# A change to a kernel

A Trainium2 kernel in Tile for eight cores. Each change is traced through the code before it is run; then its result is given, and at the end why.

## The inputs

From the reference program:

~~~python
kernel_name = 'mk_conv_preact_d1_conv_nchw384_r2_1af4f1'
_drawn_inputs = setup_float32
def setup_float32(seed: int=0):
    np.random.seed(seed)
    _w = jnp.asarray
    def _rec_inputs():
        import jax
        import jax.numpy as jnp
        _gk = jax.random.key(0)
        x = -0.0003483 + 1 * jax.random.normal(jax.random.fold_in(_gk, 1), (16, 192, 48, 48), jnp.float32)
        return x
    x = _rec_inputs()
    def _L0_conv_setup():
        import jax, jax.numpy as jnp
        import numpy as np
        EPS = 1e-12
        key = jax.random.key(0)
        k1, k2, k3 = jax.random.split(key, 3)
        b, c, H, W = (16, 192, 48, 48)
        heads = 8
        x = jax.random.normal(k1, (b, c, H, W), dtype=jnp.float32)
        w_qkv = jax.random.normal(k2, (c, 3 * c), dtype=jnp.float32) / np.sqrt(c)
        temperature = jnp.ones((1, heads, 1, 1), dtype=jnp.float32)
        w_out = jax.random.normal(k3, (c, c), dtype=jnp.float32) / np.sqrt(c)
        b_out = jnp.zeros((c,), dtype=jnp.float32)
        return {'x': x, 'w_qkv': w_qkv, 'temperature': temperature, 'w_out': w_out, 'b_out': b_out}
    _L0_conv_all = _L0_conv_setup()
    _L0_conv_in = {k: v for k, v in _L0_conv_all.items() if k in ('w_qkv', 'temperature', 'w_out', 'b_out')}
    del _L0_conv_all
    return {'x': x, 'L0_conv_w_qkv': _L0_conv_in['w_qkv'], 'L0_conv_temperature': _L0_conv_in['temperature'], 'L0_conv_w_out': _L0_conv_in['w_out'], 'L0_conv_b_out': _L0_conv_in['b_out']}
def setup_float32(seed=0):
    import zlib
    import numpy as np
    out = dict(_drawn_inputs(seed))
    spreads = {'L0_conv_temperature': (1.0, 0.2), 'L0_conv_b_out': (0.0, 0.1)}
    factors = {}
    for name, (base, spread) in spreads.items():
        noise = np.random.default_rng([zlib.crc32(name.encode()), seed]).standard_normal(out[name].shape)
        drawn = base * np.exp(spread * noise) if base else spread * noise
        out[name] = jnp.asarray(drawn.astype(out[name].dtype))
    for name, factor in factors.items():
        out[name] = (out[name] * factor).astype(out[name].dtype)
    return out
def setup_inputs():
    return {k: jnp.asarray(v).astype(jnp.bfloat16) for k, v in setup_float32(0).items()}
~~~

## The kernel

This version passes the check below.

~~~python
import numpy as np
import ml_dtypes
from concourse import mybir
from concourse import bass
from concourse.masks import make_identity
from concourse.libnrt import (
    PhysicalAddress,
    get_dma_mask_from_physical,
    logical_to_physical_core_id,
)
BF = mybir.dt.bfloat16
F32 = mybir.dt.float32
ALU = mybir.AluOpType
ACTF = mybir.ActivationFunctionType
ENG = mybir.EngineType
AX = mybir.AxisListType
PSUM = bass.MemoryType.PSUM
NB = 2
N = 2304
CH = 96
NBLK = N // 128
CUTS = ((0, 320, 768, 1280, 1792, N), (0, 448, 1088, 1728, N))
NQ = N // 4
PIECES = ((0, 256), (256, NQ))
STEPS = ((0, 2), (2, 4), (4, 6), (6, 8), (8, 9))
FOUR = ((1,), (4, 5), (2, 3), (6, 7))
THREE = ((1,), (4, 5), (2, 3, 6, 7))
ONE = ((1, 2, 3, 4, 5, 6, 7),)
GROUPS = ((FOUR, FOUR, FOUR, THREE, THREE), (FOUR, THREE, THREE, ONE))
LSC = 2.0**24
BIG = 2.0**46
RMAX = 1e12 / 4096.0
ROWK = float(np.sqrt(N / 72.0))
def input_shard_spec():
    return {"x": (("core_a", "core_b", "hbm"), None, None, None)}
def _senders(arm):
    base = arm.logical - arm.logical % 8
    dst = logical_to_physical_core_id(base, arm.node_id_4)
    masks = {}
    for r in range(1, 8):
        src = logical_to_physical_core_id(base + r, arm.node_id_4)
        masks[r] = get_dma_mask_from_physical(src, dst)
    pa = PhysicalAddress.from_phys(dst, node_id=arm.node_id_4)
    return masks, dict(pid=pa.pnc, routing_id=pa.rid)
def _constants(nc):
    ident = np.eye(CH, dtype=np.float32)
    grp = np.arange(CH) // 6
    same = (grp[:, None] == grp[None, :]).astype(np.float32)
    f32 = np.zeros((128, 4 * CH), np.float32)
    f32[0:CH, 0:CH] = ident
    f32[0:CH, CH : 2 * CH] = same / 6.0
    f32[:, 2 * CH :] = (np.arange(128)[:, None] % 32 == np.arange(192)[None, :] // 6) / 6.0
    hsel = (np.arange(CH)[None, :] // 24 == np.arange(4)[:, None]).astype(np.float32)
    b16 = np.zeros((CH, 3 * CH + 386), np.float32)
    b16[:, 0:CH] = same
    b16[:, CH : 2 * CH] = same - 12.0 * ident
    b16[0, 2 * CH : 3 * CH] = 1.0
    b16[1:5, 2 * CH : 3 * CH] = hsel
    for t in range(2):
        b16[0, (3 + t) * CH : (4 + t) * CH] = -BIG
        b16[1:5, (3 + t) * CH : (4 + t) * CH] = BIG * hsel
    b16[0, 5 * CH :] = 2.0**-87
    bf = lambda a: np.ascontiguousarray(a).astype(ml_dtypes.bfloat16)
    return (
        nc.inline_tensor(np.ascontiguousarray(f32), name="tab_f32"),
        nc.inline_tensor(bf(b16), name="tab_b16"),
    )
def kernel(tc, ins, outs):
    nc = tc.nc
    x, wqkv, temp = ins["x"], ins["L0_conv_w_qkv"], ins["L0_conv_temperature"]
    wout, bout = ins["L0_conv_w_out"], ins["L0_conv_b_out"]
    xv = x.rearrange("b (t p) h w -> b p t (h w)", t=2)
    ov = outs[0].rearrange("(r b) (t p) h w -> b p r t (h w)", b=NB, t=2)
    tab_f, tab_b = _constants(nc)
    with (
        tc.sbuf_pool(name="cst", bufs=1) as cst,
        tc.sbuf_pool(name="big", bufs=1) as big,
        tc.sbuf_pool(name="wk", bufs=1) as wk,
        tc.tile_pool(name="ps", bufs=2, space=PSUM) as ps,
    ):
        recv = []
        for b in range(NB):
            for p in range(len(CUTS[b]) - 1):
                w = CUTS[b][p + 1] - CUTS[b][p]
                recv.append(
                    [big.tile([CH, len(g), 2, w], BF, name=f"recv{b}_{p}_{g[0]}") for g in GROUPS[b][p]]
                )
        flat = [t for row in recv for t in row]
        identb = cst.tile([CH, CH], BF, name="identb")
        make_identity(nc, identb[:])
        xall = [big.tile([CH, 2, N + 2], BF, name=f"x{b}") for b in range(NB)]
        xs = [t[:, :, 2 : N + 2] for t in xall]
        xq = big.tile([128, 6, NQ], BF, name="xq")
        xqv = x[0].rearrange("(c j) h w -> c j (h w)", j=6).rearrange("c j (g n) -> g c j n", g=4)
        for k, (a, e) in enumerate(PIECES):
            for g in range(4):
                (nc.sync, nc.scalar)[g % 2].dma_start(
                    out=xq[32 * g : 32 * (g + 1), :, a:e], in_=xqv[g, :, :, a:e]
                )
        nc.scalar.preload_act_table_set("natural_log_exp_and_others")
        tf = cst.tile([128, 4 * CH], F32, name="tf")
        nc.sync.dma_start(out=tf[:], in_=tab_f[:])
        tb = cst.tile([CH, 3 * CH + 386], BF, name="tb")
        nc.sync.dma_start(out=tb[:], in_=tab_b[:])
        nc.sync.dma_start(out=xs[1][:, :, 0:512], in_=xv[1, :, :, 0:512])
        wsb = cst.tile([CH, 2, 576], BF, name="wsb")
        nc.sync.dma_start(out=wsb[:], in_=wqkv.rearrange("(t p) j -> p t j", t=2))
        tmp = cst.tile([CH, 8], BF, name="tmp")
        bo = cst.tile([1, 192], BF, name="bo")
        with nc.allow_non_contiguous_dma(reason="eight values on every partition"):
            nc.scalar.dma_start(
                out=tmp[:], in_=temp.rearrange("a h c d -> a (h c d)").to_broadcast([CH, 8])
            )
        nc.scalar.dma_start(out=bo[:], in_=bout.rearrange("(a j) -> a j", a=1))
        nc.scalar.dma_start(out=xs[1][:, :, 512:1280], in_=xv[1, :, :, 512:1280])
        nc.sync.dma_start(out=xs[1][:, :, 1280:N], in_=xv[1, :, :, 1280:N])
        for a, e in ((0, 768), (768, N)):
            nc.sync.dma_start(out=xs[0][:, :, a:e], in_=xv[0, :, :, a:e])
        wo = cst.tile([CH, 2, 192], BF, name="wo")
        nc.sync.dma_start(out=wo[:], in_=wout.rearrange("(t p) j -> p t j", t=2))
        identf = tf[0:CH, 0:CH]
        bd = tf[0:CH, CH : 2 * CH]
        sel = tf[:, 2 * CH :]
        rowc = tb[:, 0 : 2 * CH].rearrange("p (k c) -> p k c", k=2)
        warm = cst.tile([128, 256], BF, name="warm")
        nc.vector.memset(warm[:], 0.0)
        xtq = big.tile([128, NBLK // 2, 193, 2], BF, name="xtq")
        nc.vector.memset(xtq[:, :, 192, :], 1.0)
        xt1 = big.tile([128, NBLK, 193], BF, name="xt1")
        xts = [None, xt1]
        ones = cst.tile([CH, CH], BF, name="ones")
        nc.gpsimd.memset(ones[:], 1.0)
        epsc = cst.tile([CH, 2], F32, name="epsc")
        nc.gpsimd.memset(epsc[:], 1e-5)
        res = [
            [
                big.tile([CH, 2, CUTS[b][p + 1] - CUTS[b][p]], BF, name=f"res{b}_{p}")
                for p in range(len(CUTS[b]) - 1)
            ]
            for b in range(NB)
        ]
        wvt = cst.tile([CH, 2, 192], BF, name="wvt")
        wkt = cst.tile([CH, 2, 192], BF, name="wkt")
        for i in range(2):
            nc.gpsimd.tensor_tensor(
                wkt[:, i].rearrange("p (h d) -> p h d", h=8),
                wsb[:, i, 192:384].rearrange("p (h d) -> p h d", h=8),
                tmp[:].rearrange("p (h a) -> p h a", a=1).to_broadcast([CH, 8, 24]),
                ALU.mult,
            )
        ga, gb = [None, None], [None, None]
        class Unit:
            def __init__(self, b, k, m):
                self.b, self.k, self.m = b, k, m
            def tr(self, tag="py"):
                self.pt = ps.tile([128, 2, 2, CH], BF, name="pt", tag=tag, bufs=2)
                for j in range(self.m):
                    for t in range(2):
                        nc.tensor.transpose(
                            self.pt[:, j, t, :],
                            xs[self.b][:, t, (self.k + j) * 128 : (self.k + j + 1) * 128],
                            identb[:],
                        )
            def ev(self, eng):
                dst = xts[self.b][:, self.k : self.k + self.m, 0:192]
                src = self.pt[:, 0 : self.m].rearrange("p m t c -> p m (t c)")
                if eng == "v":
                    nc.vector.tensor_copy(dst, src)
                else:
                    nc.scalar.copy(dst, src)
            def mm(self, lo=0, hi=2):
                b, xt = self.b, xts[self.b]
                if self.k == 0 and lo == 0:
                    ga[b] = ps.tile([CH, 193], F32, name="ga", tag="ga", bufs=1)
                    gb[b] = ps.tile([CH, 193], F32, name="gb", tag="gb", bufs=1)
                for j in range(self.k + lo, self.k + min(hi, self.m)):
                    sp = j == NBLK - 1
                    nc.tensor.matmul(
                        ga[b][:], lhsT=xt[:, j, 0:CH], rhs=xt[:, j], start=j == 0, stop=sp,
                        skip_group_check=True,
                    )
                    nc.tensor.matmul(
                        gb[b][:, CH:193], lhsT=xt[:, j, CH:192], rhs=xt[:, j, CH:193],
                        start=j == 0, stop=sp, skip_group_check=True,
                    )
        units = [[Unit(b, 2 * u, 2) for u in range(NBLK // 2)] for b in range(NB)]
        def dummy(k, w=128):
            wp = ps.tile([128, 256], F32, name="wp", tag="t", bufs=2)
            for _ in range(k):
                nc.tensor.matmul(
                    wp[:, 0:w], lhsT=warm[:, 0:128], rhs=warm[:, 0:w], start=True, stop=True
                )
        def pv_tr():
            pv[0] = ps.tile([CH, 2, 2, CH], BF, name="pv", tag="py", bufs=2)
            for t in range(2):
                for ct in range(2):
                    nc.tensor.transpose(
                        pv[0][:, t, ct, :],
                        wsb[:, ct, 384 + CH * t : 384 + CH * (t + 1)],
                        identb[:],
                    )
        def pv_ev():
            nc.vector.tensor_copy(wvt[:].rearrange("p t (c k) -> p t c k", c=2), pv[0][:])
        pv = [None]
        def chain(b, at):
            a, bb = ga[b], gb[b]
            sb = wk.tile([CH, 2], BF, name="sb")
            mv = wk.tile([CH, 2, 2], F32, name="mv")
            raw = wk.tile([CH, CH], F32, name="raw")
            so = ps.tile([CH, 2, 2], F32, name="so", tag="sm", bufs=2)
            if b == 0:
                for k in (2, 0, 1):
                    for t in range(2):
                        nc.tensor.matmul(
                            so[:, 1, t : t + 1], lhsT=sel[:, CH * t : CH * (t + 1)],
                            rhs=sqa[:, k : k + 1], start=k == 2 and t == 0, stop=False,
                            skip_group_check=True,
                        )
            else:
                nc.tensor.matmul(
                    so[:, 1], lhsT=bd, rhs=epsc[:], start=True, stop=False, skip_group_check=True
                )
            at("pre")
            for dst in (mv[:, 0], sb):
                nc.vector.tensor_scalar(dst[:, 0:1], a[:, 192:193], 1.0 / N, None, ALU.mult)
                nc.vector.tensor_scalar(dst[:, 1:2], bb[:, 192:193], 1.0 / N, None, ALU.mult)
            nc.scalar.copy(raw[:], a[:, CH:192])
            if b == 1:
                junk = wk.tile([CH, CH], BF, name="junk")
                for t, g in enumerate((a[:, 0:CH], bb[:, CH:192])):
                    nc.vector.scalar_tensor_tensor(
                        junk[:], g, 1.0 / N, identf, ALU.mult, ALU.mult,
                        accum_out=mv[:, 1, t : t + 1],
                    )
            rp = ps.tile([1, 2, 2, CH], F32, name="rp", tag="sm", bufs=2)
            for t in range(2):
                nc.tensor.matmul(
                    rp[:, :, t, :], lhsT=sb[:, t : t + 1], rhs=rowc, start=True, stop=True,
                    skip_group_check=True,
                )
            at("rp")
            for k in range(b + 1):
                nc.tensor.matmul(
                    so[:, k], lhsT=bd, rhs=mv[:, k], start=False, stop=k == b,
                    skip_group_check=True,
                )
            nc.tensor.matmul(
                bb[:, 0:CH], lhsT=raw[:], rhs=identf, start=False, stop=False,
                skip_group_check=True,
            )
            at("stats")
            rw = wk.tile([1, 2, 2, CH], BF, name="rw")
            nc.scalar.activation(rw[:], rp[:], ACTF.Copy, scale=ROWK)
            at("so")
            dv = wk.tile([CH, 2], F32, name="dv")
            mq = wk.tile([CH, 2], F32, name="mq")
            for t in range(2):
                nc.vector.tensor_scalar(
                    mq[:, t : t + 1], so[:, 0, t : t + 1], so[:, 0, t : t + 1],
                    so[:, 1, t : t + 1], ALU.mult, ALU.subtract,
                )
            nc.vector.tensor_scalar(xall[b][:, :, 1], so[:, 0, :], -1.0, None, ALU.mult)
            nc.scalar.activation(dv[:], mq[:], ACTF.Ln, scale=-1.0)
            nc.scalar.activation(dv[:], dv[:], ACTF.Exp, scale=-0.5)
            at("var")
            for k in range(2):
                ra, rb = rw[:, k], rw[:, 1 - k]
                nc.tensor.matmul(
                    a[:, 0:192], lhsT=ra[:, 0], rhs=rb.rearrange("p t c -> p (t c)"),
                    start=False, stop=k == 1, skip_group_check=True,
                )
                nc.tensor.matmul(
                    bb[:, 0:192], lhsT=ra[:, 1], rhs=rb.rearrange("p t c -> p (t c)"),
                    start=False, stop=k == 1, skip_group_check=True,
                )
            gs = wk.tile([CH, 2, 192], BF, name="gs")
            nc.vector.tensor_copy(gs[:, 0], a[:, 0:192])
            nc.scalar.copy(gs[:, 1], bb[:, 0:192])
            dw = wk.tile([CH, 2, 384], BF, name="dw")
            dk = wk.tile([CH, 2, 192], BF, name="dk")
            nc.vector.tensor_scalar(dw[:, 0, 192:384], wsb[:, 0, 192:384], dv[:, 0:1], None, ALU.mult)
            nc.scalar.mul(dw[:, 1, 192:384], wsb[:, 1, 192:384], dv[:, 1:2])
            for i in range(2):
                nc.vector.tensor_scalar(
                    dw[:, i, 0:192], wsb[:, i, 0:192], dv[:, i : i + 1], None, ALU.mult
                )
                (nc.vector if b else nc.gpsimd).tensor_scalar(
                    dk[:, i], wkt[:, i], dv[:, i : i + 1], None, ALU.mult
                )
            at("gs")
            tk = ps.tile([CH, 2, 192], F32, name="tk", tag="t", bufs=2)
            tps = [ps.tile([CH, 192], F32, name="tp", tag=g, bufs=2) for g in ("t", "sm")]
            for dst, c in (((tk[:, 0], tk[:, 1]), 192), (tps, 0)):
                for i in range(2):
                    for j in range(2):
                        nc.tensor.matmul(
                            dst[i][:], lhsT=gs[:, j, CH * i : CH * (i + 1)],
                            rhs=dw[:, j, c : c + 192], start=j == 0, stop=j == 1,
                            skip_group_check=True,
                        )
            sp = ps.tile([CH, 386], F32, name="sp", tag="sm", bufs=2)
            nc.tensor.matmul(
                sp[:], lhsT=tb[0:5, 2 * CH : 3 * CH], rhs=tb[0:5, 3 * CH :],
                start=True, stop=False, skip_group_check=True,
            )
            at("T")
            tq = wk.tile([CH, 2, 192], BF, name="tq")
            prk = wk.tile([CH, 2, 192], BF, name="prk")
            prq = wk.tile([CH, 2, 192], BF, name="prq")
            nc.vector.tensor_tensor(prk[:], tk[:], dw[:, :, 192:384], ALU.mult)
            for i in range(2):
                nc.scalar.copy(tq[:, i], tps[i][:])
                nc.vector.tensor_tensor(prq[:, i], tq[:, i], dw[:, i, 0:192], ALU.mult)
            at("pr")
            for i in range(2):
                for t in range(2):
                    nc.tensor.matmul(
                        sp[:, 384 + t : 385 + t],
                        lhsT=prk[:, i, CH * t : CH * (t + 1)], rhs=ones[:, 0:1],
                        start=False, stop=False, skip_group_check=True,
                    )
            for i in range(2):
                for t in range(2):
                    nc.tensor.matmul(
                        sp[:, CH * t : CH * (t + 1)],
                        lhsT=dk[:, i, CH * t : CH * (t + 1)],
                        rhs=tq[:, i, CH * t : CH * (t + 1)],
                        start=False, stop=False, skip_group_check=True,
                    )
            for i in range(2):
                nc.tensor.matmul(
                    sp[:, 192:384], lhsT=ones[:], rhs=prq[:, i],
                    start=False, stop=i == 1, skip_group_check=True,
                )
            at("norm")
            nr = wk.tile([CH, 194], F32, name="nr")
            nc.scalar.activation(nr[:], sp[:, 192:386], ACTF.Ln, scale=LSC)
            nc.scalar.activation(nr[:], nr[:], ACTF.Exp, scale=-0.5)
            nrk = wk.tile([CH, 2], F32, name="nrk")
            lo = wk.tile([CH, 2, CH], F32, name="lo")
            lj = wk.tile([CH, 2, CH], F32, name="lj")
            ng = wk.tile([CH, 2], F32, name="ng")
            ex = wk.tile([CH, 2, CH], BF, name="ex")
            sm = wk.tile([CH, 2], F32, name="smx")
            aa = wk.tile([CH, 2, CH], BF, name="aa")
            at("rn")
            nc.vector.tensor_scalar(nrk[:], nr[:, 192:194], RMAX, -(2.0**24), ALU.min, ALU.mult)
            for t in range(2):
                nc.vector.scalar_tensor_tensor(
                    lo[:, t], nr[:, CH * t : CH * (t + 1)], RMAX, sp[:, CH * t : CH * (t + 1)],
                    ALU.min, ALU.mult,
                )
            for t in range(2):
                nc.vector.tensor_scalar(
                    lj[:, t], lo[:, t], nrk[:, t : t + 1], None, ALU.mult, ALU.min,
                    accum_out=ng[:, t : t + 1],
                )
                nc.scalar.activation(
                    ex[:, t], lj[:, t], ACTF.Exp, scale=-1.0,
                    bias=ng[:, t : t + 1], accum_out=sm[:, t : t + 1],
                )
            at("exp")
            for t in range(2):
                nc.vector.reciprocal(sm[:, t : t + 1], sm[:, t : t + 1])
                nc.vector.tensor_scalar(aa[:, t], ex[:, t], sm[:, t : t + 1], None, ALU.mult)
            at("aa")
            ct = wk.tile([CH, 2, 192], BF, name="ct")
            ms = wk.tile([CH, 2, 192], BF, name="ms", bufs=2)
            cps = [ps.tile([CH, 192], F32, name="cp", tag="sm", bufs=2) for _ in range(2)]
            mps = [ps.tile([CH, 192], F32, name="mp", tag="t", bufs=2) for _ in range(2)]
            for t in range(2):
                nc.tensor.matmul(cps[t][:], lhsT=aa[:, t], rhs=wvt[:, t], start=True, stop=True)
                nc.scalar.copy(ct[:, t], cps[t][:])
            at("ct")
            for t in range(2):
                for i in range(2):
                    nc.tensor.matmul(
                        mps[i][:], lhsT=ct[:, t, CH * i : CH * (i + 1)], rhs=wo[:, t],
                        start=t == 0, stop=t == 1, skip_group_check=True,
                    )
            ys, bp = first(b)
            at("mp")
            nc.vector.tensor_scalar(ms[:, 0], mps[0][:], dv[:, 0:1], None, ALU.mult)
            nc.scalar.mul(ms[:, 1], mps[1][:], dv[:, 1:2])
            at("ms")
            bias = wk.tile([CH, 2], F32, name="bias", bufs=2)
            outp[b] = (ms, bias)
            n, w, lo, hi = span(b, 0, 0)
            for i in range(2):
                nc.tensor.matmul(
                    ys[0][:, 0 : w + 1], lhsT=ms[:, i, 0:CH], rhs=xall[b][:, i, 1 : w + 2],
                    start=False, stop=i == 1, skip_group_check=True,
                )
            for i in range(2):
                nc.tensor.matmul(
                    bp[:], lhsT=ms[:, i, CH:192], rhs=xall[b][:, i, 1:2],
                    start=False, stop=i == 1, skip_group_check=True,
                )
            for i in range(2):
                nc.tensor.matmul(
                    ys[1][:, 0:w], lhsT=ms[:, i, CH:192], rhs=xs[b][:, i, lo:hi],
                    start=False, stop=i == 1, skip_group_check=True,
                )
            nc.scalar.copy(bias[:, 1:2], bp[:])
            dst = res[b][0]
            nc.vector.scalar_tensor_tensor(
                dst[:, 0], ys[0][:, 1 : w + 1], ys[0][:, 0:1], xs[b][:, 0, lo:hi], ALU.add, ALU.add
            )
            nc.scalar.activation(dst[:, 1], ys[1][:, 0:w], ACTF.Identity, bias=bias[:, 1:2])
            nc.vector.tensor_copy(bias[:, 0:1], ys[0][:, 0:1])
            send(b, 0)
        sqa = cst.tile([128, len(PIECES) + 1], F32, name="sqa")
        nc.gpsimd.memset(sqa[:, len(PIECES) :], 1.5e-5)
        sqj = xt1[:].rearrange("p k c -> p (k c)")[:, 0 : 6 * NQ].rearrange("p (j n) -> p j n", j=6)
        def squares(p):
            lo, hi = PIECES[p]
            nc.scalar.activation(
                sqj[:, :, lo:hi], xq[:, :, lo:hi], ACTF.Square,
                scale=float(1.0 / np.sqrt(N)), accum_out=sqa[:, p : p + 1],
            )
        def spin(lo, hi):
            nc.vector.transpose(
                xtq[:].rearrange("p m c a -> p m (c a)")[:, lo:hi, 0:384].bitcast(F32).rearrange(
                    "p m (c j) -> p j m c", j=6
                ),
                xq[:, :, 64 * lo : 64 * hi].bitcast(F32),
            )
        def gram(lo, hi):
            for m in range(lo, hi):
                for k in range(2):
                    e = dict(
                        start=m == 0 and k == 0, stop=m == NBLK // 2 - 1 and k == 1,
                        skip_group_check=True,
                    )
                    nc.tensor.matmul(
                        ga[0][:], lhsT=xtq[:, m, 0:CH, k], rhs=xtq[:, m, :, k], **e
                    )
                    nc.tensor.matmul(
                        gb[0][:, CH:193], lhsT=xtq[:, m, CH:192, k], rhs=xtq[:, m, CH:193, k], **e
                    )
        outp = [None, None]
        def span(b, p, c):
            w = CUTS[b][p + 1] - CUTS[b][p]
            n = -(-w // 512)
            w //= n
            lo = CUTS[b][p] + c * w
            return n, w, lo, lo + w
        def part(b, ys, t, i, p, c):
            n, w, lo, hi = span(b, p, c)
            nc.tensor.matmul(
                ys[t][:, 0:w], lhsT=outp[b][0][:, i, CH * t : CH * (t + 1)],
                rhs=xs[b][:, i, lo:hi], start=i == 0, stop=i == 1,
            )
        def first(b):
            n, w, lo, hi = span(b, 0, 0)
            ys = [
                ps.tile([CH, 512], F32, name="y", tag=("py", "sm")[t], bufs=2) for t in range(2)
            ]
            bp = ps.tile([CH, 1], F32, name="bp", tag="sm", bufs=2)
            nc.tensor.matmul(
                ys[1][:, 0:w], lhsT=identb[:], rhs=xs[b][:, 1, lo:hi], start=True,
                stop=False, skip_group_check=True,
            )
            for t in range(2):
                nc.tensor.matmul(
                    (ys[0][:, 0:1], bp[:])[t], lhsT=bo[:, CH * t : CH * (t + 1)], rhs=ones[0:1, 0:1],
                    start=True, stop=False, skip_group_check=True,
                )
            return ys, bp
        def evac(b, p, c, ys, add, stage=None):
            n, w, lo, hi = span(b, p, c)
            bias = outp[b][1]
            dst = res[b][p][:, :, c * w : (c + 1) * w]
            if stage in (None, 1):
                nc.vector.scalar_tensor_tensor(
                    dst[:, 0], ys[0][:, 0:w], bias[:, 0:1], xs[b][:, 0, lo:hi], ALU.add, ALU.add
                )
            if stage in (None, 2):
                nc.scalar.activation(dst[:, 1], ys[1][:, 0:w], ACTF.Identity, bias=bias[:, 1:2])
            if stage in (None, 3):
                if add:
                    nc.vector.tensor_tensor(dst[:, 1], dst[:, 1], xs[b][:, 1, lo:hi], ALU.add)
                if c == n - 1:
                    send(b, p)
        def apply(b, p, c):
            ys = []
            for t in range(2):
                ys.append(ps.tile([CH, 512], F32, name="y", tag=("py", "t")[t], bufs=2))
                for i in range(2):
                    part(b, ys, t, i, p, c)
            evac(b, p, c, ys, True)
        def rows(ys, b, p, t):
            n, w, lo, hi = span(b, p, 0)
            if t:
                nc.tensor.matmul(
                    ys[1][:, 0:w], lhsT=identb[:], rhs=xs[b][:, 1, lo:hi], start=True, stop=False
                )
            for i in range(2):
                nc.tensor.matmul(
                    ys[t][:, 0:w], lhsT=outp[b][0][:, i, CH * t : CH * (t + 1)],
                    rhs=xs[b][:, i, lo:hi], start=i == 0 and t == 0, stop=i == 1,
                )
        def outs2():
            return [
                ps.tile([CH, 512], F32, name="y", tag=("py", "t")[t], bufs=2) for t in range(2)
            ]
        offs = [0]
        for row in recv:
            offs.append(offs[-1] + len(row))
        def slot(b, p):
            return b * (len(CUTS[0]) - 1) + p
        def send(b, p):
            s = slot(b, p)
            for arm in tc.SwitchCoreId([ENG.Pool], n=256):
                masks, to = _senders(arm)
                r = arm.logical % 8
                if r:
                    g, q = next((k, q) for k, q in enumerate(GROUPS[b][p]) if r in q)
                    cc.remote_dma(
                        recv[s][g][:, q.index(r)], res[b][p][:],
                        remote_sem=cc.sems[offs[s] + g], dma_engine_mask=masks[r], **to,
                    )
                elif s == 0:
                    cc.wait_entry_barrier(synchronizes=[])
        def drain(seq):
            keys = [(int(e[0]), int(e[2]), "OABCD".index(e[1]) - 1) for e in seq.split()]
            for arm in tc.SwitchCoreId([ENG.Pool, ENG.SP], n=256):
                masks, to = _senders(arm)
                if arm.logical % 8 == 0:
                    for b, p, g in keys:
                        s = slot(b, p)
                        lo, hi = CUTS[b][p], CUTS[b][p + 1]
                        if g < 0:
                            nc.sync.dma_start(out=ov[b][:, 0, :, lo:hi], in_=res[b][p][:])
                            continue
                        cc.wait_inc(
                            cc.sems[offs[s] + g],
                            sum(bin(masks[q]).count("1") for q in GROUPS[b][p][g]),
                            acquire=[recv[s][g][:]],
                        )
                        for k, r in enumerate(GROUPS[b][p][g]):
                            nc.sync.dma_start(out=ov[b][:, r, :, lo:hi], in_=recv[s][g][:, k])
        U = units[1]
        hooks0 = {
            "pre": lambda: U[0].tr(),
            "stats": lambda: U[1].tr(),
            "so": lambda: U[0].ev("a"),
            "var": lambda: U[1].ev("v"),
            "gs": lambda: (pv_tr(), dummy(7), pv_ev(), U[2].tr()),
            "T": lambda: U[0].mm(0, 1),
            "pr": lambda: U[2].ev("a"),
            "norm": lambda: (
                U[0].mm(1, 2), U[3].tr("t"), U[4].tr("t"), U[1].mm(), U[5].tr(), U[2].mm(),
                U[3].ev("v"),
            ),
            "rn": lambda: (U[5].ev("a"), U[3].mm(), U[6].tr()),
            "exp": lambda: (U[4].ev("v"), U[4].mm(), U[7].tr(), U[5].mm()),
            "aa": lambda: U[6].ev("v"),
            "ct": lambda: U[8].tr(),
            "mp": lambda: U[7].ev("v"),
            "ms": lambda: U[8].ev("v"),
        }
        late = []
        hooks1 = {
            "pre": lambda: (late.append(outs2()), rows(late[0], 0, 4, 0)),
            "rp": lambda: rows(late[0], 0, 4, 1),
            "so": lambda: evac(0, 4, 0, late[0], False),
            "gs": lambda: dummy(8),
            "T": lambda: dummy(8),
            "exp": lambda: dummy(16),
        }
        with tc.collective(
            replica_groups=[list(range(8))], shared_outs=[t[:] for t in flat],
            sems=offs[-1],
        ) as cc:
            with tc.manual_schedule(engines={ENG.PE, ENG.DVE, ENG.Activation, ENG.Pool, ENG.SP}):
                dummy(14, 256)
                ga[0] = ps.tile([CH, 193], F32, name="ga", tag="ga", bufs=1)
                gb[0] = ps.tile([CH, 193], F32, name="gb", tag="gb", bufs=1)
                for p in range(2):
                    squares(p)
                nc.gpsimd.memset(xt1[:, :, 192:193], 1.0)
                for lo, hi in STEPS:
                    spin(lo, hi)
                    gram(lo, hi)
                chain(0, lambda k: hooks0.get(k, lambda: None)())
                apply(0, 1, 0)
                apply(0, 2, 0)
                for u in U[6:]:
                    u.mm()
                drain("0O0 0A0 0O1 0B0 0C0 0A1 0D0 0O2 0B1 0A2 0C1 0D1 0B2 0C2 0D2")
                ys = outs2()
                for t in range(2):
                    rows(ys, 0, 3, t)
                evac(0, 3, 0, ys, False)
                chain(1, lambda k: hooks1.get(k, lambda: None)())
                drain("0O3 0A3 0B3 0O4 0A4 0C3 0B4 1O0 1A0 0C4 1B0 1C0 1D0")
                for p in range(1, len(CUTS[1]) - 1):
                    apply(1, p, 0)
                    apply(1, p, 1)
                    drain(("1O1 1A1 1B1 1C1", "1O2 1A2 1B2 1C2", "1O3 1A3")[p - 1])
~~~

## The check

Each version is built for the chip and then run in the instruction-level simulator with its race detector on. The run must end, and the outputs must be finite and agree with the reference within bounds. A version can fail by a data race, a semaphore race, a deadlock, NaN or inf, wrong values, a read of memory that it has not written, or a refusal by the build. The simulator fills memory that was never written with NaN and refuses most reads of bytes that still belong to an earlier tile. Tile gives a tile its slot at its first write; tiles of one tag take their slots in the order in which the code first writes them, while other ready work may be reordered; a deadlock over slots is found when the kernel is built. The race detector takes semaphore waits and drains, with what follows from them, as order. Queue order serves between TensorE's matmuls and transposes, except in the row-tile case below; on another engine it does not order a compute instruction's write after an earlier compute instruction's read, whatever the distance. It also counts as data races, when nothing orders them, two engines on one PSUM bank and 32-partition quadrant, reads included; two matmuls from different row tiles of one tiling mode into one bank and quadrant; and two Pool instructions in which different Q7 cores both read or both write the same 16 partitions, the cores being counted from each operand's start partition. A wait on an engine's compute instruction covers its earlier compute instructions. Most reads of SBUF or PSUM bytes last written under another tensor's name are refused, padding included.

## Change 1, to the kernel above

~~~diff
--- before.py
+++ after.py
@@ -93,10 +93,9 @@
         xq = big.tile([128, 6, NQ], BF, name="xq")
         xqv = x[0].rearrange("(c j) h w -> c j (h w)", j=6).rearrange("c j (g n) -> g c j n", g=4)
         for k, (a, e) in enumerate(PIECES):
-            for g in range(4):
-                (nc.sync, nc.scalar)[g % 2].dma_start(
-                    out=xq[32 * g : 32 * (g + 1), :, a:e], in_=xqv[g, :, :, a:e]
-                )
+            (nc.sync, nc.scalar)[k].dma_start(
+                out=xq[:, :, a:e], in_=xqv[:, :, :, a:e]
+            )
         nc.scalar.preload_act_table_set("natural_log_exp_and_others")
         tf = cst.tile([128, 4 * CH], F32, name="tf")
         nc.sync.dma_start(out=tf[:], in_=tab_f[:])
~~~

### Trace

1. The diff has one hunk, inside the `for k, (a, e) in enumerate(PIECES)` loop.
   - The inner `for g in range(4)` disappears.
   - Eight loads (four 32-partition blocks times two pieces) become two loads.
   - The target changes from `xq[32 * g : 32 * (g + 1), :, a:e]` to `xq[:, :, a:e]`, and the source from `xqv[g, :, :, a:e]` to `xqv[:, :, :, a:e]`.
   - The queue index changes from `g % 2` to `k`. No tile, tag, PSUM bank or explicit semaphore changes.

2. Queue index. `PIECES = ((0, 256), (256, NQ))` has two entries, so `k` is 0 and then 1, and `(nc.sync, nc.scalar)[k]` is in range. Both queues are HWDGE, source and target are both bf16, and there is no cast or transpose. The engine choice is legal.

3. Source view. `x[0]` is [192, 48, 48].
   - `"(c j) h w -> c j (h w)", j=6` gives c = 32, j = 6 and 2304 columns, with steps 13824, 2304 and 1.
   - `"c j (g n) -> g c j n", g=4` gives [4, 32, 6, 576] with steps 576, 13824, 2304 and 1.
   - Before the change, indexing with `g` left [32, 6, w] against the target slice [32, 6, w].
   - Now the source is [4, 32, 6, 256] for the first piece and [4, 32, 6, 320] for the second.

4. Target view. `xq` is [128, 6, 576], so the slice is [128, 6, 256] and then [128, 6, 320]. Element counts agree: 4·32·6·256 = 196608 = 128·6·256, and 245760 on both sides for the second piece. The ranks do not agree: four dimensions against three.

5. Would the order be right if the two sides were walked flat? Partition 32g + c, row j, column n pairs with source (g, c, j, n). For g = 0, c = 0 that is partition 0; for g = 2, c = 5 it is partition 69; for g = 3, c = 31 it is partition 127. This equals the old placement, so a flat pairing would carry the right values.

6. Can the two patterns be brought to one common form of three dimensions?
   - On the source, g steps 576 and c steps 13824. Fusing them would need a step of 32·13824 for g, so g and c do not fuse.
   - c and j do fuse (13824 = 6·2304), giving [576, 4], [2304, 192], [1, 256].
   - On the target, the 128 partitions do not fuse with j as one element step, because j moves inside a partition.
   - A common cut therefore needs boundaries after g, after c and after j: [4, 32, 6, w], four real dimensions. The columns do not fuse with j either, since w is 256 or 320 and the row step is 576 on the target.

7. What would that cut mean on the SBUF side? Splitting 128 partitions into 4 by 32 makes a non-leading dimension step whole partitions. The Trainium skill's DMA page warns that such an SBUF pattern builds but is mis-addressed, because the partition comes from dimension 0 alone. If the builder keeps the target as [128, 6, w] and the source as four dimensions, that hazard does not arise. The same page takes the engine count from each side's slowest dimension, here 4 and 128, which gives k = 4: slower, with no value changed.

8. Does any printed line show a load with unequal ranks accepted? `wsb[:]` [96, 2, 576] meets a rearranged [96, 2, 576]. `tmp[:]` [96, 8] meets a broadcast [96, 8]. `bo[:]` [1, 192] meets [1, 192]. `xs[1][:, :, 0:512]` meets [96, 2, 512]. The drains move [96, 2, w] one `k` at a time. Each pair has the same shape and at most three dimensions. The builder's acceptance of a [128, 6, w] and [4, 32, 6, w] pair is not printed, and the Trainium skill does not say.

9. Readers of `xq`. `squares(0)` reads columns 0:256 and `squares(1)` reads 256:576. `spin` reads `64 * lo : 64 * hi`: 0:128 first, 256:384 in the middle trip, 512:576 last. Between them the two loads write all 128 partitions and all 576 columns. Tile derives the waits from the tracked writes, so no unwritten byte and no race appears if the loads are built.

10. Descriptor limit. The first piece has 128·6 = 768 runs of 512 bytes, and 768/4 = 192 per engine, far below 65,535. This closes.

11. Weighing. Values, coverage, ordering and limits hold under a flat pairing. The riskiest access is the new `dma_start` with a four-dimensional source against a three-dimensional target, whose common form needs four dimensions and a split partition axis. No printed line closes it. The forecast leans towards a build refusal on that operand pair, with a pass as the main alternative.

Verdict before the run: the build refuses it (chance of passing: 42 in 100).

### Result

The version passed the check.

## Why change 1 passed

A near version read memory that it had not written, or went out of bounds:

~~~text
concourse.bass_interp.WorkerFailure: Worker process crashed during simulation: 1 (exit code 1), 2 (exit code 1), 3 (exit code 1), 4 (exit code 1), 5 (exit code 1), 6 (exit code 1), 7 (exit code 1), 8 (exit code 1)
Worker 1 raised ValueError: xq_142: access pattern [[110592, 4], [576, 192], [1, 256]] at element offset 0, with 2-byte elements, spans bytes [0, 220544) of each partition, counted from the tensor's first byte there, but the tensor's bytes there are [0, 6912). On trn2 a run past the end does not wrap into the next partition: it lands on whatever is allocated after the tensor in the same one. Keep the access inside the tensor, or allocate one tensor that covers the whole range
[cut]
~~~

From that version to this one:

~~~diff
--- before.py
+++ after.py
@@ -95,5 +95,5 @@
         for k, (a, e) in enumerate(PIECES):
             (nc.sync, nc.scalar)[k].dma_start(
-                out=xq[:, :, a:e].rearrange("(g c) j n -> g c j n", g=4), in_=xqv[:, :, :, a:e]
+                out=xq[:, :, a:e], in_=xqv[:, :, :, a:e]
             )
         nc.scalar.preload_act_table_set("natural_log_exp_and_others")
~~~

The riskiest place is the new target operand, `out=xq[:, :, a:e]`, paired with the four-dimensional source `xqv[:, :, :, a:e]`. The target keeps its 128 partitions whole in dimension 0, and only columns inside `xq`'s row follow.

The near version split that axis with `.rearrange("(g c) j n -> g c j n", g=4)`. Its message shows what this does: the pattern `[[110592, 4], [576, 192], [1, 256]]` has 4 as its leading dimension and fuses c with j into 192 steps of 576. In one partition that spans bytes [0, 220544), since (191·576 + 256)·2 = 220544, while the row holds 6·576·2 = 6912 bytes. The Trainium skill's DMA page states the rule: the partition comes from dimension 0 only, and later steps run along that same partition, here past the end of the tensor's row.

With the whole slice the source's walk order g, c, j, n meets partition 32g + c, row j, column n, as in the old loop. The run accepted the unequal ranks and the values agreed. Likely the two sides are paired by element order; no printed line shows how. The two pieces cover columns 0:256 and 256:576 on all 128 partitions, so `squares` and `spin` read only written bytes.

On a chip. No chip run of this version is shown, and a pass in the simulator leaves that open.

The trace in hindsight. Step 11 went wrong. It made "the new `dma_start` with a four-dimensional source against a three-dimensional target" a likely refusal, after step 8 found only that no other printed load has unequal ranks. That is the absence of an example, not a rule against the pair. Step 6's "A common cut therefore needs boundaries after g, after c and after j" holds for a common form, but step 11 took it that both sides must have one. Steps 4 and 5 already had equal counts, 196608 and 245760, and the right placement, and step 7 noted that a target left as [128, 6, w] meets no hazard; the printed slice `xq[:, :, a:e]` is exactly that.

Step 7's k = 4 was stated as settled, although it depends on how the source is carried in the instruction, which is not printed. Step 10 builds its 192 per engine on it; even all 768 runs on one engine stay far below 65,535, so that check still closes.

To carry over. When several block loads are merged into one DMA, check that the SBUF side keeps its partitions whole in dimension 0 and that the DRAM side's walk order matches it element by element; unequal ranks alone did not make this build fail.
